# A change to a kernel

A Trainium2 kernel in Tile for eight cores. Each change is traced through the code before it is run; then its result is given, and at the end why.

## The inputs

From the reference program:

~~~python
kernel_name = 'mk_vit_tower_cls_d1_tok_img512_r4_086c2f'
~~~

The reference program's inputs, by name, type and shape, before any split over the cores:

~~~text
x: bfloat16 [64, 2, 104, 104]
cls_tok: bfloat16 [1, 1, 128]
L0_tok_gamma: bfloat16 [10, 104, 104]
L0_tok_beta: bfloat16 [10, 104, 104]
L0_tok_W: bfloat16 [128, 10, 8, 8]
L0_tok_b: bfloat16 [128]
L0_attn_Wq: bfloat16 [128, 128]
L0_attn_Wk: bfloat16 [128, 128]
L0_attn_Wv: bfloat16 [128, 128]
L0_attn_memory0: bfloat16 [128, 128]
L0_ffn_W: bfloat16 [7, 160, 160]
L0_ffn_b: bfloat16 [7, 160]
~~~

## The kernel

This version passes the check below.

~~~python
from concourse import mybir
import concourse.bass as bass
import concourse.tile as tile
import numpy as np
import ml_dtypes
from concourse.replica_groups import logical_to_physical_core_id, CoreAddress, get_dma_mask_from_physical
BF = mybir.dt.bfloat16
F32 = mybir.dt.float32
AL = mybir.AluOpType
AF = mybir.ActivationFunctionType
G = [list(range(8))]
AX = mybir.AxisListType.X
CH = [(0, 4), (4, 7), (7, 11), (11, 13)]
HALF = [(0, 7), (7, 13)]
PIECES = [(0, 4), (4, 7), (7, 13)]
GO = [0, 3, 4, 1, 2]
NPIX = 10.0 * 104 * 104
def input_shard_spec():
    return {}
def _consts():
    bf = ml_dtypes.bfloat16
    ca = np.zeros((128, 288), dtype=bf)
    for p in range(128):
        ca[p, p] = 1
    for s in range(2):
        for b in range(64):
            ca[64 * s + b, 128 + 2 * b + s] = 1
    for g in range(5):
        for c in range(2):
            for s in range(2):
                ca[g * 4 + c * 2 + s, 256 + c * 10 + g * 2 + s] = 1
    cb = np.zeros((128, 976), dtype=bf)
    for q in range(4):
        for k in range(2):
            for s in range(2):
                cb[q * 4 + k * 2 + s, (2 * q + s) * 64:(2 * q + s) * 64 + 64] = 1
    for p in range(128):
        cb[p, 512 + p % 64] = 1
        cb[p, 512 + 64 + p % 64] = 1
    cen = np.eye(128) - 1.0 / 128
    cb[:, 640:768] = cen.astype(bf)
    for b in range(64):
        cb[b, 768 + b] = 1
    cb[:, 832] = 1.0 / 128
    for q in range(4):
        for s in range(2):
            cb[:, 836 + q * 4 + s] = -1
            cb[:, 852 + q * 4 + 2 + s] = 1
    for q in range(16):
        for sx in range(2):
            cb[0, 896 + q * 4 + 2 + sx] = 1
    for c in range(2):
        for i in range(8):
            for j in range(8):
                px = c * 64 + i * 8 + j
                h = 0 if i < 4 else 1
                cb[px, 960 + h] = 1
                if j < 4:
                    cb[px, 960 + 4 + 2 + h] = 1
                else:
                    cb[px, 960 + 8 + 2 + h] = 1
    ct = np.zeros((8, 128, 144), dtype=bf)
    gm = np.ones((8, 128, 5, 13, 2), dtype=bf)
    for r in range(8):
        sr = min(2 * r, 11)
        for s in range(2):
            row = sr + s
            ok = (r <= 5) or (r == 6 and s == 1)
            for half in range(2):
                w = 1.0 if (row == 0 and half == 0) or (row == 12 and half == 1) else 2.0
                ct[r, 64 * s:64 * s + 64, half] = (1 + 2 * w) if ok else 0
                ct[r, 64 * s:64 * s + 64, 2 + half] = -w if ok else 0
            ct[r, 64 * s:64 * s + 64, 4] = 0.0 if ok else 1e30
            for c in range(2):
                for i in range(8):
                    for j in range(8):
                        px = c * 64 + i * 8 + j
                        for g in range(1, 5):
                            down = g >= 3
                            right = g in (2, 4)
                            if down and row == 0 and i < 4:
                                gm[r, px, g, :, s] = 0
                            if (not down) and row == 12 and i >= 4:
                                gm[r, px, g, :, s] = 0
                            if (not right) and j < 4:
                                gm[r, px, g, 0, s] = 0
                            if right and j >= 4:
                                gm[r, px, g, 12, s] = 0
    ct[:, :, 6:136] = gm.reshape(8, 128, 130)
    for r in range(8):
        ct[r, :, 136:136 + r] = 1
    return ca, cb, ct
def kernel(tc, ins, outs):
    nc = tc.nc
    out = outs[0]
    V, S, P, T = nc.vector, nc.scalar, nc.gpsimd, nc.tensor
    ET = mybir.EngineType
    ca_np, cb_np, ct_np = _consts()
    cad = nc.inline_tensor(ca_np, name="cad")
    cbd = nc.inline_tensor(cb_np, name="cbd")
    ctd = nc.inline_tensor(ct_np, name="ctd")
    with tc.sbuf_pool(name="sbuf", bufs=1) as pool, tc.psum_pool(name="pa", bufs=3) as ppa, tc.psum_pool(name="pb", bufs=3) as ppb, tc.psum_pool(name="pm", bufs=2) as pm:
        def sb(shape, dt, name):
            return pool.tile(shape, dt, name=name)
        def A(shape, dt, name):
            return ppa.tile(shape, dt, name=name, tag="a")
        def B(shape, dt, name):
            return ppb.tile(shape, dt, name=name, tag="b")
        def M(shape, dt, name):
            return pm.tile(shape, dt, name=name, tag="m")
        x = ins["x"][:, :, :, :].rearrange("b c i j -> b c (i j)")
        gb_in = [ins[n][:, :, :].rearrange("g i j -> g (i j)") for n in ("L0_tok_gamma", "L0_tok_beta")]
        xs = [sb([128, 8 + 1664 + 8], BF, f"xs{c}") for c in range(2)]
        xm = [t[:, 8:8 + 1664] for t in xs]
        wz = sb([128, 512], BF, "wz")
        gmr = [sb([20, 832], BF, f"gmr{k}") for k in range(2)]
        ca = sb([128, 288], BF, "ca")
        cb = sb([128, 976], BF, "cb")
        ct = sb([128, 144], BF, "ct")
        mi = sb([128, 7, 128], BF, "mi")
        W = sb([128, 640], BF, "W")
        W3 = sb([128, 4, 128], BF, "W3")
        brow = sb([1, 128], BF, "brow")
        ccol = sb([128, 1], BF, "ccol")
        crow = sb([64, 128], BF, "crow")
        wsq = sb([1, 2], F32, "wsq")
        sta = sb([128, 8, 2], F32, "sta")
        Sall = sb([128, 8, 128], BF, "Sall")
        oa = sb([128, 8, 13, 128], BF, "oa")
        o = sb([128, 13, 128], BF, "o")
        GX = {ET.PE, ET.Activation, ET.DVE, ET.Pool, ET.SP}
        def img(c, off, n):
            v = x[:, c, 0:n]
            return bass.AP(v.tensor, v.offset + off, [list(v.ap[0]), [1, n]])
        ncol = len(PIECES)
        with tc.collective(replica_groups=G, shared_outs=[sta[:], Sall[:], oa[:]], sems=2 + 2 * ncol) as cc, tc.manual_schedule(engines=GX):
            sems = cc.sems
            V.memset(xs[0][0:64, 0:424], 0.0)
            V.memset(xs[0][64:128, 0:8], 0.0)
            V.memset(xs[1][64:128, 1256:1680], 0.0)
            V.memset(xs[1][0:64, 1672:1680], 0.0)
            V.memset(xs[1][:, 0:8], 0.0)
            V.memset(xs[0][:, 1672:1680], 0.0)
            V.memset(wz[:], 0.0)
            for arm in tc.SwitchCoreId([ET.SP, ET.Activation], n=128):
                r = arm.logical % 8
                r0 = min(2 * r, 11) * 832
                D = nc.sync.dma_start
                D(out=xm[0][64:128], in_=img(0, r0 + 416, 1664))
                S.dma_start(out=gmr[0][:], in_=gb_in[0][:, r0:r0 + 1664].rearrange("g (s f) -> g s f", s=2))
                if r == 0:
                    D(out=xm[0][0:64, 416:1664], in_=img(0, r0, 1248))
                else:
                    D(out=xm[0][0:64], in_=img(0, r0 - 416, 1664))
                D(out=xm[1][0:64], in_=img(1, r0 - 416, 1664))
                n1 = 1248 if r >= 6 else 1664
                D(out=xm[1][64:128, 0:n1], in_=img(1, r0 + 416, n1))
                D(out=ct[:], in_=ctd[r])
                D(out=W[:], in_=ins["L0_tok_W"][:, :, :, :].rearrange("e c i j -> e (c i j)"))
                D(out=gmr[1][:], in_=gb_in[1][:, r0:r0 + 1664].rearrange("g (s f) -> g s f", s=2))
            P.dma_start(out=ca[:], in_=cad[:])
            nc.sync.dma_start(out=cb[:], in_=cbd[:])
            for i, n in enumerate(["L0_attn_Wq", "L0_attn_Wk", "L0_attn_Wv", "L0_attn_memory0"]):
                nc.sync.dma_start(out=W3[:, (0, 1, 3, 2)[i]], in_=ins[n][:, :])
            P.dma_start(out=crow[:], in_=ins["cls_tok"][0, :, :].broadcast_to([64, 128]))
            gt = sb([128, 5, 16, 2, 2], BF, "gt")
            V.memset(wsq[:], 1.0)
            eps7 = sb([128, 1], F32, "eps7")
            V.memset(eps7[:], 1e-7)
            V.memset(gt[:], 0.0)
            dum = M([128, 512], F32, "dum")
            def warm(n):
                for k in range(n):
                    T.matmul(dum[:], wz[:, 0:128], wz[:], start=True, stop=True)
            warm(7)
            S.activation(wsq[:, 1:2], wsq[:, 0:1], AF.Sqrt)
            ident = ca[:, 0:128]
            perm = ca[:, 128:256]
            selc = [ca[0:20, 256:266], ca[0:20, 266:276]]
            mk = cb[0:16, 0:512].rearrange("p (q b) -> p q b", b=64)
            cen = cb[:, 640:768]
            d64 = cb[:, 768:832]
            o128 = cb[:, 832:833]
            selk = [cb[:, 836:852], cb[:, 852:868]]
            krow = cb[0:1, 896:960]
            wcol = cb[:, 960:972].rearrange("p (k f) -> p k f", k=3)
            pf = sb([128, 8], F32, "pf")
            cf = sb([128, 128], F32, "cf")
            xp = sb([128, 13, 128], BF, "xp")
            xq = [sb([128, 14, 128], BF, f"xq{a}") for a in range(2)]
            def relay(eng, dst, w0, w1, row0, col0, c):
                n = w1 - w0
                base = 8 + row0 * 104 + col0 + 8 * w0
                src = xs[c][:, base:base + 7 * 104 + 8 * n]
                src = bass.AP(src.tensor, src.offset, [list(src.ap[0]), [8, n], [104, 8], [1, 8]])
                d = dst[:, w0:w1, 64 * c:64 * c + 64].rearrange("p w (i j) -> p w i j", i=8)
                (S.copy if eng is S else eng.tensor_copy)(d, src)
            gmx = [sb([20, 13, 64], BF, f"gmx{k}") for k in range(2)]
            def grelay(eng, k):
                eng.tensor_copy(gmx[k][:].rearrange("p w (i j) -> p w i j", j=8), gmr[k][:].rearrange("p (i w j) -> p w i j", i=8, w=13))
            gps = []
            def gtrans(k, gf=None):
                if gf is None:
                    gf = M([128, 160], F32, f"gps{k}")
                g = gf[:, 0:130].rearrange("p (j k) -> p j k", k=10)
                for j in range(13):
                    for c in range(2):
                        T.matmul(g[64 * c:64 * c + 64, j], gmx[k][:, j], selc[c], start=True, stop=True)
                gps.append((g, gf))
            gtm = sb([128, 5, 13, 2], BF, "gtm")
            def gview(k):
                return gps[k][0].rearrange("p j (g s) -> p g j s", s=2)
            st = sb([128, 2, 6], F32, "st")
            sqx = sb([128, 2, 128], BF, "sqx")
            (a0, b0), (a1, b1) = HALF
            grelay(P, 0)
            gtrans(0)
            warm(4)
            cls = sb([128, 64], BF, "cls")
            cst = sb([64, 8], F32, "cst")
            cj = sb([64, 128], F32, "cj")
            accs = sb([128, 2, 4], F32, "accs")
            junk = sb([128, 416], BF, "junk")
            junkv = sb([128, 416], BF, "junkv")
            for c in range(2):
                relay(V, xp, a0, b0, 4, 0, c)
                relay(V, xq[0], a0, b0 + 1, 0, -4, c)
                relay(V, xq[1], a0, b0 + 1, 8, -4, c)
                if c == 0:
                    relay(V, xp, a1, b1, 4, 0, c)
                    relay(P, xq[0], a1 + 1, b1 + 1, 0, -4, c)
                    relay(P, xq[1], a1 + 1, b1 + 1, 8, -4, c)
                    P.dma_start(out=brow[:], in_=ins["L0_tok_b"][:].unsqueeze(0))
                else:
                    relay(P, xp, a1, b1, 4, 0, c)
                    relay(P, xq[0], a1 + 1, b1 + 1, 0, -4, c)
                    relay(P, xq[1], a1 + 1, b1 + 1, 8, -4, c)
                if c == 1:
                    S.activation(sqx[:, 0:2], xp[:, 0:13:12], AF.Square)
                for h in range(2):
                    v = xs[c][:, 424 + 416 * h:840 + 416 * h]
                    i = 2 * c + h
                    if c == 0:
                        V.tensor_scalar(junkv[:], v, 1.0, 0.0, AL.mult, AL.add, accum_out=accs[:, 0, i:i + 1])
                    if c == 0:
                        S.activation(junk[:], v, AF.Square, accum_out=accs[:, 1, i:i + 1])
                if c == 0:
                    S.copy(gt[:, :, 0:13, 0, :], gview(0))
                    S.activation(cj[:], crow[:], AF.Copy, scale=1.0 / 128, accum_out=cst[:, 2:3])
                    S.activation(cj[:], crow[:], AF.Square, accum_out=cst[:, 1:2])
            V.tensor_tensor(gtm[:], gview(0), ct[:, 6:136].rearrange("p (g j s) -> p g j s", g=5, s=2), AL.mult)
            grelay(P, 1)
            P.dma_start(out=ccol[:], in_=ins["cls_tok"][0, :, :].rearrange("o e -> e o"), allow_slow_non_contiguous=True)
            gx = sb([128, 5, 13, 64, 2], BF, "gx")
            def trans(h, al, which, d):
                a, b = HALF[h]
                n = b - a
                if which == 0:
                    d[0] = al([128, n, 64, 2], BF, f"pe{h}")
                    for k in range(n):
                        T.matmul(d[0][:, k], xp[:, a + k], perm, is_transpose=True)
                else:
                    q = which - 1
                    d[which] = al([128, n + 1, 64, 2], BF, f"p{q}{h}")
                    for k in range(n + 1):
                        T.matmul(d[which][:, k], xq[q][:, a + k], perm, is_transpose=True)
            def srcs(h, d):
                n = HALF[h][1] - HALF[h][0]
                return [d[0][:, 0:n], d[2][:, 0:n], d[2][:, 1:n + 1], d[1][:, 0:n], d[1][:, 1:n + 1]]
            def gam(h, srcs, g):
                a, b = HALF[h]
                V.tensor_tensor(gx[:, g, a:b], srcs[g], gtm[:, g, a:b].unsqueeze(2).broadcast_to([128, b - a, 64, 2]), AL.mult)
            SS = sb([128, 2, 2, 128], BF, "SS")
            cv = [None] * 4
            def conv(c, al, gs):
                a, b = CH[c]
                if cv[c] is None:
                    cv[c] = al([128, b - a, 128], F32, f"cv{c}")
                for g in gs:
                    T.matmul(cv[c][:].rearrange("p j t -> p (j t)"), WT[:, g], gx[:, g, a:b].rearrange("p j b s -> p j s b"), start=(g == GO[0]), stop=False)
            d0, d1 = {}, {}
            WT = sb([128, 5, 128], BF, "WT")
            WX = sb([128, 2, 128], BF, "WX")
            MP = sb([128, 2, 128], BF, "MP")
            McT, P0cT = MP[:, 0], MP[:, 1]
            WvT = sb([128, 128], BF, "WvT")
            Y = sb([128, 2, 128], BF, "Y")
            Y2 = sb([128, 128], BF, "Y2")
            GT = sb([128, 64], BF, "GT")
            GB = sb([16, 4, 128], BF, "GB")
            vcl = sb([1, 128], BF, "vcl")
            ucl = sb([128, 64], BF, "ucl")
            scl = sb([128, 128], BF, "scl")
            ocl = sb([64, 128], BF, "ocl")
            h2c = sb([64, 128], F32, "h2c")
            ch = sb([64, 4], F32, "ch")
            cjk = sb([64, 128], F32, "cjk")
            tot = sb([128, 2], F32, "tot")
            ms = sb([128, 10], F32, "ms")
            dg = sb([128, 2, 64], BF, "dg")
            srow = sb([16, 64], BF, "srow")
            St = sb([16, 8, 64], BF, "St")
            trans(0, A, 0, d0)
            wps = M([128, 5, 128], BF, "wps")
            for g in range(5):
                T.matmul(wps[:, g], W[:, 128 * g:128 * g + 128], ident, is_transpose=True)
            trans(0, A, 1, d0)
            trans(0, A, 2, d0)
            s0 = srcs(0, d0)
            def accum(k, h):
                S.activation(junk[:], xs[1][:, 424 + 416 * h:840 + 416 * h], (AF.Copy, AF.Square)[k], accum_out=accs[:, k, 2 + h:3 + h])
            accum(1, 0)
            S.copy(WT[:], wps[:])
            accum(1, 1)
            trans(1, B, 0, d1)
            tx = M([128, 2, 2, 128], F32, "tx")
            for q in range(2):
                T.matmul(tx[:, 0, q], xp[:, 12 * q], ident, start=True, stop=True)
            for q in range(2):
                T.matmul(tx[:, 1, q], sqx[:, q], ident, start=True, stop=True)
            S.copy(SS[:], tx[:])
            accum(0, 0)
            accum(0, 1)
            trans(1, B, 1, d1)
            gtile = M([128, 160], F32, "gps1")
            sf = gtile[:, 130:138].rearrange("p (k f) -> p k f", k=2)
            for k in range(2):
                for q in range(2):
                    T.matmul(sf[:, k], SS[:, k, q], wcol[:, q + 1], start=(q == 0), stop=(q == 1))
            trans(1, B, 2, d1)
            gtrans(1, gtile)
            s1 = srcs(1, d1)
            S.copy(gt[:, :, 0:13, 1, :], gview(1))
            tps = M([128, 2, 128], BF, "tps")
            T.matmul(tps[:, 0], W3[:, 2], ident, is_transpose=True)
            T.matmul(tps[:, 1], W3[:, 3], ident, is_transpose=True)
            S.copy(WX[:], tps[:])
            for g in GO:
                gam(0, s0, g)
            conv(0, A, GO[0:3])
            gam(1, s1, GO[0])
            V.tensor_copy(pf[:], ct[:, 0:8])
            P.tensor_tensor(cst[:, 4:5], cst[:, 2:3], cst[:, 2:3], AL.mult)
            P.tensor_scalar(cst[:, 3:4], cst[:, 1:2], 1.0 / 128, 1e-5, AL.mult, AL.add)
            P.tensor_tensor(cst[:, 5:6], cst[:, 3:4], cst[:, 4:5], AL.subtract)
            V.reciprocal(cst[:, 5:6], cst[:, 5:6])
            P.tensor_scalar(cst[:, 6:7], cst[:, 5:6], 64.0, None, AL.mult)
            V.tensor_tensor(st[:, :, 4:6], sf[:, :, 2:4], pf[:, 2:4].unsqueeze(1).broadcast_to([128, 2, 2]), AL.mult)
            V.tensor_tensor(st[:, :, 0:4].rearrange("p k (c h) -> p k c h", c=2), accs[:].rearrange("p k (c h) -> p k c h", c=2), pf[:, 0:2].unsqueeze(1).unsqueeze(1).broadcast_to([128, 2, 2, 2]), AL.mult)
            sp = sb([128, 2], F32, "sp")
            V.tensor_reduce(sp[:], st[:], AX, AL.add)
            P.tensor_scalar(cf[:], cb[:, 512:640], 1.0 / NPIX, None, AL.mult)
            cc.remote_dma_broadcast_einops(sta[:], sp[:], remote_sem=sems[0], repeat="R p f -> S p R f")
            for g in GO[1:5]:
                gam(1, s1, g)
            P.tensor_copy(cls[:], ccol[:].broadcast_to([128, 64]))
            P.tensor_tensor(mi[:], ident.unsqueeze(1).broadcast_to([128, 7, 128]), ct[:, 136:143].unsqueeze(2).broadcast_to([128, 7, 128]), AL.mult)
            GTp = M([128, 64], F32, "GTp")
            for g in range(5):
                T.matmul(GTp[:], WT[:, g], gt[:, g].rearrange("p j k s -> p (j k s)"), start=(g == 0), stop=False)
            T.matmul(GTp[:], brow[:], krow, start=False, stop=True)
            S.copy(GT[:], GTp[:])
            conv(0, A, GO[3:4])
            GBp = M([16, 4, 128], BF, "GBp")
            for c, (a, b) in enumerate(CH):
                T.matmul(GBp[:, c], GT[:, 4 * a:4 * a + 16], ident, is_transpose=True)
            S.copy(GB[:], GBp[:])
            conv(0, A, GO[4:5])
            mps = M([128, 2, 128], F32, "mps")
            T.matmul(mps[:, 0], W3[:, 0], W3[:, 1], start=True, stop=True)
            T.matmul(mps[:, 1], W3[:, 0], WX[:, 0], start=True, stop=True)
            S.copy(Y[:], mps[:])
            conv(1, A, GO[0:3])
            cc.wait_inc(sems[0], 16, acquire=[sta[:]])
            V.tensor_reduce(tot[:], sta[:].rearrange("p r k -> p k r"), AX, AL.add)
            sps = M([128, 512], F32, "sps")
            def fill(k):
                for _ in range(k):
                    T.matmul(sps[:, 320:512], wz[:, 0:128], wz[:, 0:192], start=True, stop=True)
            T.matmul(sps[:, 0:2], cf[:], tot[:], start=True, stop=True)
            S.activation(ms[:, 8:9], sps[:, 0:1], AF.Square)
            S.activation(ms[:, 2:3], sps[:, 1:2], AF.Identity, bias=eps7[:])
            S.copy(ms[:, 0:1], sps[:, 0:1])
            S.activation(ms[:, 1:2], ms[:, 8:9], AF.Sqrt, bias=ms[:, 2:3], scale=-1.0)
            V.tensor_scalar(dg[:, 0], d64, ms[:, 0:1], None, AL.mult)
            V.tensor_scalar(dg[:, 1], d64, ms[:, 1:2], None, AL.mult)
            conv(1, A, GO[3:5])
            mp2 = M([128, 3, 128], F32, "mp2")
            T.matmul(mp2[:, 0], Y[:, 0], cen, start=True, stop=True)
            T.matmul(mp2[:, 1], cen, Y[:, 1], start=True, stop=True)
            T.matmul(mp2[:, 2], cen, WX[:, 1], start=True, stop=True)
            for k in range(2):
                T.matmul(sps[0:16, 64:128], selk[k], dg[:, k], start=(k == 0), stop=(k == 1))
            S.activation(WvT[:], mp2[:, 2], AF.Copy, scale=0.01)
            S.copy(srow[:], sps[0:16, 64:128])
            S.copy(Y2[:], mp2[:, 0])
            S.copy(P0cT, mp2[:, 1])
            conv(2, A, GO[0:4])
            V.tensor_tensor(St[:], mk, srow[:].unsqueeze(1).broadcast_to([16, 8, 64]), AL.mult)
            V.tensor_tensor(ms[:, 3:4], ms[:, 1:2], ms[:, 1:2], AL.mult)
            V.scalar_tensor_tensor(ms[:, 5:6], ms[:, 3:4], 1e-5, pf[:, 4:5], AL.mult, AL.add)
            V.reciprocal(ms[:, 7:8], ms[:, 3:4])
            epc = ms[:, 5:6]
            hX = sb([128, 13, 128], BF, "hX")
            Ux = sb([128, 13, 128], BF, "Ux")
            sq = sb([128, 13, 128], BF, "sq")
            ht = sb([128, 13, 128], BF, "ht")
            hz = sb([128, 13, 128], BF, "hz")
            vv = sb([128, 13, 128], BF, "vv")
            t1 = sb([128, 13], F32, "t1")
            t2 = sb([128, 13], F32, "t2")
            e2 = sb([128, 13], F32, "e2")
            vs = sb([128, 13], F32, "vs")
            rsd = sb([128, 13], F32, "rsd")
            zd = sb([128, 13], F32, "zd")
            Fb = sb([128, 3, 2, 128], BF, "Fb")
            St_b = sb([128, 128], BF, "St_b")
            T0b = sb([128, 128], BF, "T0b")
            def corr(c):
                n = CH[c][1] - CH[c][0]
                T.matmul(cv[c][:].rearrange("p j t -> p (j t)"), GB[:, c], St[:, 0:2 * n], start=False, stop=True)
            corr(0)
            corr(1)
            conv(2, A, GO[4:5])
            corr(2)
            mp3 = M([128, 128], F32, "mp3")
            T.matmul(mp3[:], Y2[:], cen, start=True, stop=True)
            T.matmul(sps[0:1, 128:256], ccol[:], WvT[:], start=True, stop=True)
            stb = B([128, 512], F32, "stb")
            stp = stb[:, 0:26].rearrange("p (k j) -> p k j", k=2)
            vp = [None] * 4
            tp = [None] * 2
            def tok(c):
                a, b = CH[c]
                for j in range(a, b):
                    T.matmul(tp[c // 2][:, j - CH[c // 2 * 2][0]], hX[:, j], ident, is_transpose=True)
                for j in range(a, b):
                    T.matmul(vp[c][:, j - a], hX[:, j], WvT[:], start=True, stop=True)
            def stats(c):
                a, b = CH[c]
                for j in range(a, b):
                    T.matmul(stp[:, 0, j:j + 1], hX[:, j], o128, start=True, stop=True)
                for j in range(a, b):
                    T.matmul(stp[:, 1, j:j + 1], sq[:, j], o128, start=True, stop=True)
            def chain(a, b):
                S.activation(t1[:, a:b], stp[:, 0, a:b], AF.Square)
                V.scalar_tensor_tensor(t2[:, a:b], stp[:, 1, a:b], epc, t1[:, a:b], AL.add, AL.subtract)
                V.reciprocal(vs[:, a:b], t2[:, a:b])
            def vsc(c):
                a, b = CH[c]
                V.tensor_tensor(vv[:, a:b], vp[c][:], vs[:, a:b].unsqueeze(2).broadcast_to([128, b - a, 128]), AL.mult)
            def hte(eng, c):
                a, b = CH[c]
                q0 = CH[c // 2 * 2][0]
                (S.copy if eng is S else V.tensor_copy)(ht[:, a:b], tp[c // 2][:, a - q0:b - q0])
            def facc(c):
                a, b = CH[c]
                for j in range(a, b):
                    for s in range(2 if c < 3 else 1):
                        T.matmul(Fp[s][:], ht[64 * s:64 * s + 64, j], vv[64 * s:64 * s + 64, j], start=(j == 0), stop=(j == b - 1), skip_group_check=True)
            def tacc(c):
                a, b = CH[c]
                for j in range(a, b):
                    T.matmul(Tp[:, 0:128], ht[:, j], vv[:, j], start=(j == 0), stop=(j == 12))
            def uproj(c, al):
                a, b = CH[c]
                up = al([128, b - a, 128], F32, f"up{c}")
                T.matmul(up[:].rearrange("p j t -> p (j t)"), McT, hX[:, a:b].rearrange("p j t -> p (j t)"), start=True, stop=True)
                return up
            def hxe(eng, c):
                a, b = CH[c]
                (S.copy if eng is S else V.tensor_copy)(hX[:, a:b], cv[c][:])
            def sqe(eng, c):
                a, b = CH[c]
                if eng is S:
                    S.activation(sq[:, a:b], cv[c][:], AF.Square)
                else:
                    eng.tensor_tensor(sq[:, a:b], hX[:, a:b], hX[:, a:b], AL.mult)
            pos = [None] * 4
            offm = {}
            scal = [A, A, A]
            def scores(grps, eng):
                ncols = sum((CH[c][1] - CH[c][0] - jj) * 64 for c, jj in grps)
                nm = f"{grps[0][0]}_{grps[0][1]}"
                scp = A([128, ncols], F32, f"scp{nm}")
                scs = sb([128, ncols], BF, f"scs{nm}")
                off = 0
                for c, jj in grps:
                    a, b = CH[c]
                    n = b - a
                    w = (n - jj) * 64
                    for s in range(2):
                        T.matmul(scp[64 * s:64 * s + 64, off:off + w], hX[:, a + jj, 64 * s:64 * s + 64], Ux[:, a + jj:b, 64 * s:64 * s + 64], start=True, stop=True)
                    for q in range(jj, n):
                        offm[(c, jj, q)] = (scs, off + 64 * (q - jj))
                    off += w
                (S.copy if eng is S else V.tensor_copy)(scs[:], scp[:])
            def base_(c, al):
                a, b = CH[c]
                n = b - a
                po = al([128, n, 128], F32, f"po{c}")
                pos[c] = po
                for j in range(n):
                    T.matmul(po[:, j], hX[:, a + j], P0cT, start=(j == 0), stop=False)
            def fbase(c):
                a, b = CH[c]
                for j in range(b - a):
                    for s in range(2):
                        T.matmul(pos[c][64 * s:64 * s + 64, j], Ux[:, a + j, 64 * s:64 * s + 64], Fb[:, c - 1, s], start=False, stop=False)
            def apply_(c):
                a, b = CH[c]
                for j in range(b - a):
                    for jj in range(j + 1):
                        scs, off = offm[(c, jj, j)]
                        for s in range(2):
                            T.matmul(pos[c][64 * s:64 * s + 64, j], scs[64 * s:64 * s + 64, off:off + 64], vv[64 * s:64 * s + 64, a + jj], start=False, stop=False)
            def resid(c):
                a, b = CH[c]
                T.matmul(pos[c][:].rearrange("p j t -> p (j t)"), ident, hz[:, a:b].rearrange("p j t -> p (j t)"), start=False, stop=False)
            Pb = sb([128, 2, 128], BF, "Pb")
            bn = sb([128, 13, 6], F32, "bn")
            f = sb([128, 8, 13], F32, "f")
            sm = sb([128, 13, 2], F32, "sm")
            def pfin(c):
                a, b = CH[c]
                for j in range(b - a):
                    for s in range(2):
                        T.matmul(pos[c][64 * s:64 * s + 64, j], Ux[:, a + j, 64 * s:64 * s + 64], Pb[:, s], start=False, stop=(j == b - a - 1))
            def bstat(c):
                a, b = CH[c]
                return [lambda j=j: V.bn_stats(bn[:, j], pos[c][:, j - a]) for j in range(a, b)]
            def small(a, b):
                q = slice(a, b)
                return [
                    lambda: V.tensor_tensor(f[:, 1, q], bn[:, q, 1], bn[:, q, 4], AL.subtract),
                    lambda: V.tensor_tensor(sm[:, q], bn[:, q, 1:3], bn[:, q, 4:6], AL.add),
                    lambda: V.scalar_tensor_tensor(f[:, 1, q], f[:, 1, q], 32.0, f[:, 1, q], AL.mult, AL.mult),
                    lambda: V.tensor_tensor(f[:, 3, q], sm[:, q, 1], e2[:, q], AL.add),
                    lambda: V.tensor_tensor(f[:, 3, q], f[:, 3, q], f[:, 1, q], AL.add),
                    lambda: V.reciprocal(f[:, 3, q], f[:, 3, q]),
                    lambda: S.activation(f[:, 4, q], f[:, 3, q], AF.Sqrt, scale=128.0)]
            def small2(a, b):
                q = slice(a, b)
                return [
                    lambda: V.scalar_tensor_tensor(f[:, 5, q], sm[:, q, 0], -0.5, f[:, 4, q], AL.mult, AL.mult),
                    lambda: V.tensor_tensor(f[:, 4, q], f[:, 4, q], rsd[:, q], AL.add)]
            def fin(c, engs):
                a, b = CH[c]
                for j in range(b - a):
                    A_, B_ = f[:, 4, a + j:a + j + 1], f[:, 5, a + j:a + j + 1]
                    if engs[j] is S:
                        S.activation(o[:, a + j], pos[c][:, j], AF.Identity, bias=B_, scale=A_)
                    else:
                        V.tensor_scalar(o[:, a + j], pos[c][:, j], A_, B_, AL.mult, AL.add)
            def run(*ls):
                ls = [list(l) for l in ls]
                while any(ls):
                    for l in ls:
                        if l:
                            l.pop(0)()
            def chain0(a, b):
                V.tensor_copy(t1[:, a:b], stp[:, 0, a:b])
                V.scalar_tensor_tensor(t1[:, a:b], t1[:, a:b], -1.0, t1[:, a:b], AL.mult, AL.mult)
            def chain(a, b):
                V.scalar_tensor_tensor(t2[:, a:b], stp[:, 1, a:b], epc, t1[:, a:b], AL.add, AL.add)
                V.reciprocal(vs[:, a:b], t2[:, a:b])
            def means(c):
                for j in range(*CH[c]):
                    T.matmul(stp[:, 0, j:j + 1], hX[:, j], o128, start=True, stop=True)
            def sqs(c):
                for j in range(*CH[c]):
                    T.matmul(stp[:, 1, j:j + 1], sq[:, j], o128, start=True, stop=True)
            def hzv(a, b):
                V.tensor_tensor(hz[:, a:b], ht[:, a:b], zd[:, a:b].unsqueeze(2).broadcast_to([128, b - a, 128]), AL.mult)
            hxe(S, 0)
            hxe(S, 1)
            S.copy(McT, mp3[:])
            hxe(S, 2)
            S.activation(vcl[:], sps[0:1, 128:256], AF.Copy, scale=cst[0:1, 6:7])
            sqe(V, 0)
            sqe(V, 1)
            sqe(P, 2)
            means(0)
            chain0(0, 4)
            tp[0] = A([128, 7, 128], BF, "tpA")
            vp[0] = A([128, 4, 128], F32, "vp0")
            tok(0)
            sqs(0)
            chain(0, 4)
            T.matmul(sps[:, 256:320], McT, cls[:], start=True, stop=True)
            T.matmul(sps[:, 320:448], crow[0:1], vcl[:], start=True, stop=True)
            S.copy(ucl[:], sps[:, 256:320])
            S.copy(scl[:], sps[:, 320:448])
            conv(3, B, GO)
            corr(3)
            means(1)
            sqs(1)
            chain0(4, 7)
            vsc(0)
            chain(4, 7)
            hxe(S, 3)
            sqe(P, 3)
            vp[1] = A([128, 3, 128], F32, "vp1")
            tok(1)
            hte(S, 0)
            hte(S, 1)
            vsc(1)
            means(2)
            tp[1] = B([128, 6, 128], BF, "tpB")
            vp[2] = B([128, 4, 128], F32, "vp2")
            tok(2)
            sqs(2)
            vp[3] = stb[:, 256:512].rearrange("p (j e) -> p j e", j=2)
            tok(3)
            means(3)
            sqs(3)
            chain0(7, 13)
            chain(7, 13)
            hte(S, 2)
            hte(S, 3)
            Tp = M([128, 512], F32, "Tp")
            def tfill(k):
                for _ in range(k):
                    T.matmul(Tp[:, 128:512], wz[:, 0:128], wz[:, 0:384], start=False, stop=False)
            tacc(0)
            up0 = uproj(0, A)
            Fp = [M([128, 128], F32, "Fp0"), A([128, 128], F32, "Fp1")]
            facc(0)
            tacc(1)
            tfill(2)
            vsc(2)
            for j in (11, 12):
                S.activation(vv[:, j], vp[3][:, j - 11], AF.Copy, scale=vs[:, j:j + 1])
            S.copy(Fb[:, 0, 0], Fp[0][:])
            S.copy(Fb[:, 0, 1], Fp[1][:])
            S.copy(Ux[:, 0:4], up0[:])
            tacc(2)
            tacc(3)
            S.copy(St_b[:], Tp[:, 0:128])
            cc.remote_dma_broadcast_einops(Sall[:], St_b[:], remote_sem=sems[1], repeat="R p f -> S p R f")
            facc(1)
            V.tensor_copy(Fb[:, 1, 0], Fp[0][:])
            V.tensor_copy(Fb[:, 1, 1], Fp[1][:])
            up1 = uproj(1, A)
            base_(0, B)
            S.activation(zd[:], t2[:], AF.Sqrt, scale=ms[:, 7:8])
            up2 = uproj(2, A)
            facc(2)
            S.copy(Fb[:, 2, 0], Fp[0][:])
            S.copy(Fb[:, 2, 1], Fp[1][:])
            V.tensor_copy(Ux[:, 4:7], up1[:])
            scores([(0, 0), (0, 1)], S)
            hzv(0, 4)
            scores([(0, 2), (0, 3)], V)
            for j in range(7, 13):
                P.tensor_scalar(hz[:, j], ht[:, j], zd[:, j:j + 1], None, AL.mult)
            resid(0)
            facc(3)
            S.copy(T0b[:], Fp[0][:])
            apply_(0)
            V.tensor_copy(Ux[:, 7:11], up2[:])
            S.activation(cst[:, 7:8], cst[:, 5:6], AF.Sqrt)
            S.activation(rsd[:], vs[:], AF.Sqrt)
            V.tensor_scalar(e2[:], t2[:], 1.28e-3, None, AL.mult)
            hzv(4, 7)
            pxp = M([128, 128], F32, "pxp")
            T.matmul(pxp[:], ident, scl[:], start=True, stop=False)
            cp2 = M([64, 128], F32, "cp2")
            T.matmul(cp2[:], cls[:], P0cT, start=True, stop=False)
            T.matmul(cp2[:], ucl[:], scl[:], start=False, stop=True)
            V.scalar_tensor_tensor(h2c[:], cp2[:], cst[:, 7:8], crow[:], AL.mult, AL.add)
            cb6 = sb([64, 6], F32, "cb6")
            V.bn_stats(cb6[:], h2c[:])
            V.bn_aggr(ch[:, 0:2], cb6[:])
            P.tensor_scalar(ch[:, 1:2], ch[:, 1:2], 1e-5, None, AL.add)
            cc.wait_inc(sems[1], 16, acquire=[Sall[:]])
            for k in range(7):
                T.matmul(pxp[:], mi[:, k], Sall[:, k], start=False, stop=(k == 6))
            S.copy(Pb[:, 0], pxp[:])
            V.tensor_tensor(Pb[:, 1], pxp[:], T0b[:], AL.add)
            V.reciprocal(ch[:, 1:2], ch[:, 1:2])
            S.activation(ch[:, 2:3], ch[:, 1:2], AF.Sqrt)
            P.tensor_tensor(ch[:, 3:4], ch[:, 0:1], ch[:, 2:3], AL.mult)
            P.tensor_scalar(ch[:, 2:3], ch[:, 2:3], 1.0, None, AL.add)
            P.tensor_scalar(ocl[:], h2c[:], ch[:, 2:3], ch[:, 3:4], AL.mult, AL.subtract)
            scores([(1, 0), (1, 1), (1, 2)], S)
            pfin(0)
            base_(1, B)
            resid(1)
            up3 = uproj(3, A)
            S.copy(Ux[:, 11:13], up3[:])
            fbase(1)
            apply_(1)
            pfin(1)
            scores([(2, 0), (2, 1)], S)
            base_(2, B)
            resid(2)
            scores([(2, 2), (2, 3), (3, 0), (3, 1)], S)
            fbase(2)
            apply_(2)
            pfin(2)
            base_(3, A)
            resid(3)
            fbase(3)
            apply_(3)
            pfin(3)
            b1 = bstat(1)
            b2 = bstat(2)
            b3 = bstat(3)
            run(bstat(0))
            run(small(0, 4))
            run(b1)
            run(small2(0, 4))
            fin(0, [S, S, S, S])
            run(small(4, 7), b2[:1])
            run(b2[1:])
            run(small2(4, 7))
            fin(1, [V, V, V])
            run(b3)
            run(small(7, 13))
            run(small2(7, 13))
            fin(2, [S, S, S, S])
            fin(3, [V, V])
            outv = out[:, :, :]
            for arm in tc.SwitchCoreId([ET.Pool, ET.SP], n=128):
                me = arm.logical % 8
                base = arm.logical - me
                tgt = logical_to_physical_core_id(base, 0)
                if me == 0:
                    cc.wait_entry_barrier(synchronizes=[oa[:]])
                    def store(eng, src, r0, r1, a, b):
                        if r0 == 6:
                            eng.dma_start(out=outv[:, 157 + a:157 + b, :], in_=src[64:128, a:b])
                            return
                        ov = outv[:, 0:1, :]
                        dims = [[13 * 128, 2], [170 * 128, 64]]
                        if r1 > r0 + 1:
                            dims.append([26 * 128, r1 - r0])
                        dst = bass.AP(ov.tensor, ov.offset + (1 + 26 * r0 + a) * 128, dims + [[1, (b - a) * 128]])
                        eng.dma_start(out=dst, in_=src)
                    def own(k):
                        a, b = PIECES[k]
                        store(nc.sync, o[:, a:b].rearrange("p t e -> p (t e)"), 0, 1, a, b)
                    own(0)
                    own(1)
                    for k, (a, b) in enumerate(PIECES):
                        for far in range(2):
                            rs = [1, 2, 3] if not far else [4, 5, 6]
                            tot_inc = 0
                            for r in rs:
                                m = get_dma_mask_from_physical(logical_to_physical_core_id(base + r, 0), tgt)
                                tot_inc += bin(m).count("1")
                            cc.wait_inc(sems[2 + 2 * k + far], tot_inc, acquire=[oa[:, rs[0]:rs[-1] + 1, a:b]])
                            for r in rs:
                                store(P if r in (3, 5, 6) else nc.sync, oa[:, r] if r == 6 else oa[:, r, a:b].rearrange("p t e -> p (t e)"), r, r + 1, a, b)
                        if k == 0:
                            own(2)
                    nc.sync.dma_start(out=outv[:, 0, :], in_=ocl[:])
                elif me <= 6:
                    far = 1 if me >= 4 else 0
                    myp = logical_to_physical_core_id(arm.logical, 0)
                    pa = CoreAddress.from_physical(tgt)
                    mask = get_dma_mask_from_physical(myp, tgt)
                    for k, (a, b) in enumerate(PIECES):
                        cc.remote_dma(oa[:, me, a:b], o[:, a:b], remote_sem=sems[2 + 2 * k + far], pid=pa.pnc, routing_id=pa.rid, dma_engine_mask=mask)
~~~

## The check

Each version is built for the chip and then run in the instruction-level simulator with its race detector on. The run must end, and the outputs must be finite and agree with the reference within bounds. A version can fail by a data race, a semaphore race, a deadlock, NaN or inf, wrong values, a read of memory that it has not written, or a refusal by the build. The simulator fills memory that was never written with NaN and refuses most reads of bytes that still belong to an earlier tile. Tile gives a tile its slot at its first write; tiles of one tag take their slots in the order in which the code first writes them, while other ready work may be reordered; a deadlock over slots is found when the kernel is built.

## Change 1, to the kernel above

~~~diff
--- before.py
+++ after.py
@@ -574,48 +574,47 @@
                 V.tensor_tensor(hz[:, a:b], ht[:, a:b], zd[:, a:b].unsqueeze(2).broadcast_to([128, b - a, 128]), AL.mult)
             hxe(S, 0)
             hxe(S, 1)
-            S.copy(McT, mp3[:])
-            hxe(S, 2)
-            S.activation(vcl[:], sps[0:1, 128:256], AF.Copy, scale=cst[0:1, 6:7])
             sqe(V, 0)
             sqe(V, 1)
-            sqe(P, 2)
             means(0)
-            chain0(0, 4)
+            means(1)
+            conv(3, B, GO)
+            corr(3)
+            hxe(S, 2)
+            S.copy(McT, mp3[:])
+            S.activation(vcl[:], sps[0:1, 128:256], AF.Copy, scale=cst[0:1, 6:7])
+            chain0(0, 7)
+            sqs(0)
+            sqs(1)
+            sqe(V, 2)
+            chain(0, 7)
+            hxe(S, 3)
             tp[0] = A([128, 7, 128], BF, "tpA")
             vp[0] = A([128, 4, 128], F32, "vp0")
+            vp[1] = A([128, 3, 128], F32, "vp1")
             tok(0)
-            sqs(0)
-            chain(0, 4)
+            sqe(V, 3)
+            tok(1)
+            vsc(0)
+            hte(S, 0)
+            hte(S, 1)
             T.matmul(sps[:, 256:320], McT, cls[:], start=True, stop=True)
             T.matmul(sps[:, 320:448], crow[0:1], vcl[:], start=True, stop=True)
             S.copy(ucl[:], sps[:, 256:320])
             S.copy(scl[:], sps[:, 320:448])
-            conv(3, B, GO)
-            corr(3)
-            means(1)
-            sqs(1)
-            chain0(4, 7)
-            vsc(0)
-            chain(4, 7)
-            hxe(S, 3)
-            sqe(P, 3)
-            vp[1] = A([128, 3, 128], F32, "vp1")
-            tok(1)
-            hte(S, 0)
-            hte(S, 1)
-            vsc(1)
             means(2)
+            means(3)
+            sqs(2)
+            sqs(3)
+            chain0(7, 13)
+            chain(7, 13)
             tp[1] = B([128, 6, 128], BF, "tpB")
             vp[2] = B([128, 4, 128], F32, "vp2")
             tok(2)
-            sqs(2)
             vp[3] = stb[:, 256:512].rearrange("p (j e) -> p j e", j=2)
             tok(3)
-            means(3)
-            sqs(3)
-            chain0(7, 13)
-            chain(7, 13)
+            vsc(1)
+            vsc(2)
             hte(S, 2)
             hte(S, 3)
             Tp = M([128, 512], F32, "Tp")
@@ -627,8 +626,6 @@
             Fp = [M([128, 128], F32, "Fp0"), A([128, 128], F32, "Fp1")]
             facc(0)
             tacc(1)
-            tfill(2)
-            vsc(2)
             for j in (11, 12):
                 S.activation(vv[:, j], vp[3][:, j - 11], AF.Copy, scale=vs[:, j:j + 1])
             S.copy(Fb[:, 0, 0], Fp[0][:])
@@ -663,6 +660,8 @@
             S.activation(rsd[:], vs[:], AF.Sqrt)
             V.tensor_scalar(e2[:], t2[:], 1.28e-3, None, AL.mult)
             hzv(4, 7)
+            up3 = uproj(3, A)
+            S.copy(Ux[:, 11:13], up3[:])
             pxp = M([128, 128], F32, "pxp")
             T.matmul(pxp[:], ident, scl[:], start=True, stop=False)
             cp2 = M([64, 128], F32, "cp2")
@@ -683,40 +682,35 @@
             P.tensor_tensor(ch[:, 3:4], ch[:, 0:1], ch[:, 2:3], AL.mult)
             P.tensor_scalar(ch[:, 2:3], ch[:, 2:3], 1.0, None, AL.add)
             P.tensor_scalar(ocl[:], h2c[:], ch[:, 2:3], ch[:, 3:4], AL.mult, AL.subtract)
+            pfin(0)
+            run(bstat(0))
             scores([(1, 0), (1, 1), (1, 2)], S)
-            pfin(0)
+            scores([(2, 0), (2, 1)], S)
+            scores([(2, 2), (2, 3), (3, 0), (3, 1)], S)
+            run(small(0, 4))
             base_(1, B)
             resid(1)
-            up3 = uproj(3, A)
-            S.copy(Ux[:, 11:13], up3[:])
             fbase(1)
             apply_(1)
             pfin(1)
-            scores([(2, 0), (2, 1)], S)
+            run(small2(0, 4))
+            fin(0, [S, S, S, S])
+            run(bstat(1))
+            run(small(4, 7))
             base_(2, B)
             resid(2)
-            scores([(2, 2), (2, 3), (3, 0), (3, 1)], S)
             fbase(2)
             apply_(2)
             pfin(2)
+            run(small2(4, 7))
+            fin(1, [S, S, S])
             base_(3, A)
             resid(3)
             fbase(3)
             apply_(3)
             pfin(3)
-            b1 = bstat(1)
-            b2 = bstat(2)
-            b3 = bstat(3)
-            run(bstat(0))
-            run(small(0, 4))
-            run(b1)
-            run(small2(0, 4))
-            fin(0, [S, S, S, S])
-            run(small(4, 7), b2[:1])
-            run(b2[1:])
-            run(small2(4, 7))
-            fin(1, [V, V, V])
-            run(b3)
+            run(bstat(2))
+            run(bstat(3))
             run(small(7, 13))
             run(small2(7, 13))
             fin(2, [S, S, S, S])
~~~

### Trace

1. The hunks in order.
   - Hunk 1 regroups the token phase. `means(0)`, `means(1)`, `conv(3, B, GO)` and `corr(3)` come first, and `chain0` and `chain` run over 0..7 instead of 0..4 and 4..7. `sqe` of chunks 2 and 3 moves from P to V. `tok(0)` and `tok(1)` become adjacent, and `means`/`sqs`/`chain` of 7..13 precede `tok(2)`. `vsc(1)` and `vsc(2)` follow `tok(3)`. It touches tags "a" (cv0-2, tpA, vp0, vp1), "b" (stb, cv3, tpB, vp2) and "m" (mp3, sps).
   - Hunk 2 drops `tfill(2)` and the old `vsc(2)`, which touch Tp and vv.
   - Hunk 3 puts `up3 = uproj(3, A)` and its copy to `Ux[:, 11:13]` before `pxp`.
   - Hunk 4 interleaves `bstat`, `small`, `small2` and `fin` with the output chunks. It issues three `scores` groups together, and `fin(1)` goes to S. It touches po0-po3, the scp tiles, bn, sm, f and o.

2. Tag "a" has three banks. Before hunk 1, cv0, cv1 and cv2 fill them. Could `tok(0)` ask for a bank whose holder is released only later on the same engine?
   - tpA is written first, then vp0, then vp1 in `tok(1)`.
   - The releasing reads are `hxe(S, 0)`, `hxe(S, 1)` and `hxe(S, 2)`, since `sqe` on V reads hX and not cv. All three precede `tok(0)` in the code.
   - On S, `hxe(S, 2)` needs only `corr(2)`, issued earlier on PE.
   - Three releases therefore meet three requests, and there is no cycle.

3. Tag "b" holds pe1, p01 and p11, read by `gam(1, s1, g)` long before.
   - The new first writes are stb in `means(0)`, cv3 in `conv(3, B, GO)`, tpB in `tok(2)` and vp2 in `tok(2)`.
   - stb stays live, because `vp[3] = stb[:, 256:512]`. Does vp2 then find a bank?
   - cv3's only evacuation is `hxe(S, 3)`, and it is issued before `tok(0)`. S reaches it after the `vcl` activation, which needs `sps[0:1, 128:256]` (written before `means(0)`) and `cst[0:1, 6:7]` (from P, much earlier).
   - vp2 takes cv3's bank. Later po0 can take tpB's bank, or vp2's after `vsc(2)`.
   - The tag order is still stb, cv3, tpB, vp2, po0, po1, po2, and each later holder has its release in front of it.

4. Engine cycles across hunk 1, followed by hand.
   - PE: means 0 and 1, conv 3, corr 3, sqs 0 and 1, tok 0, tok 1, the two sps products, means 2 and 3, sqs 2 and 3, tok 2, tok 3.
   - V: sqe 0, sqe 1, chain0(0,7), sqe 2, chain(0,7), sqe 3, vsc 0, chain0(7,13), chain(7,13), vsc 1, vsc 2.
   - S: hxe 0, 1, 2, McT, vcl, hxe 3, hte 0, hte 1, ucl, scl, hte 2, hte 3.
   - `sqs(0)` on PE waits for sqe 0 on V, which waits for hxe 0. `chain0(0, 7)` waits for means(1), already passed on PE. `sqs(2)` waits for V's sqe 2 and `sqs(3)` for V's sqe 3; V reaches both without needing PE beyond `sqs(1)`. `vsc(0)` waits for `tok(0)`, ahead of `means(2)` on PE.
   - Every wait points backward in the code order, so no cycle forms.

5. The stb bank: does a `start=True` in one column spoil another? The Trainium skill's PSUM page says the first matmul of a group clears the bank's written bits but not the data. Each stp column is a single start-and-stop matmul, so nothing accumulates there. `tok(3)` writes columns 256..511 after `chain(7, 13)` is issued, also with start and stop. PE writes and V or S reads of this one tile fall under Tile's bank tracking, so they are ordered.

6. Are values complete before use? `chain0(0, 7)` copies stp row 0 for j=0..6, after means 0 (0..3) and 1 (4..6). `chain(0, 7)` reads stp row 1 after sqs 0 and 1. For 7..12, means 2 and 3 and sqs 2 and 3 precede both. `vsc(1)` reads vs[4:7] and vp1, `vsc(2)` reads vs[7:11] and vp2, and j=11,12 use vs from the same chain. `tacc(1)` comes after `vsc(1)`, and `tacc(2)` after `vsc(2)`. `McT` is copied before its product with `cls`. V reads hX in SBUF with bf16 output for the moved `sqe`, which is legal. Nothing is left unfilled.

7. Tag "m": Tp and Fp0 need the banks of mp3 and sps. mp3 is freed by `S.copy(McT, mp3[:])`, and sps by the `scl` copy. Both precede `tacc(0)`. Dropping `tfill` leaves Tp columns 128..511 unwritten; the only read is `S.copy(St_b[:], Tp[:, 0:128])`, whose group starts at j=0 and ends at j=12. That gap is harmless.

8. Hunk 3 and tag "a": tpA, vp0 and vp1 are followed by up0, Fp1 and up1.
   - tpA is freed by hte 0 and 1, vp0 by vsc 0, vp1 by vsc 1. up2 takes up0's bank after `S.copy(Ux[:, 0:4], up0[:])`.
   - scp0_0 takes up1's bank after the V copy. scp0_2 takes Fp1's, whose last use is the `Fb[:, 2, 1]` copy, because `facc(3)` runs s=0 only.
   - up3 then takes up2's bank. Its reader `V.tensor_copy(Ux[:, 7:11], up2[:])` is written before `uproj(3, A)`. V gets there after `hzv` and the scp0_2 copy, neither behind up3.

9. Hunk 4: scp1_0, scp2_0 and scp2_2 each have an S copy, and S runs them before the Sqrt of `small(0, 4)`. Could S stall on V while PE needs S?
   - V's small(0,4) needs `bstat(0)`, which needs `pfin(0)`, ahead on PE. Scores 2 and 3 read Ux[7:13], all copied.
   - po3 in "a" needs a freed scp bank. po1 and po2 take two banks of "b" while po0 holds the third until `fin(0)`. There is no fourth request.

10. Is each `bstat(c)` after the group's end? `bstat(0)` follows `pfin(0)`, `bstat(1)` follows `pfin(1)`, and `bstat(2)` and `bstat(3)` follow `pfin(3)`. The last write to each po precedes its read. `small` reads e2 and `small2` reads rsd, both written whole before `pxp`. In `fin(1, [S, S, S])`, f columns 4..6 come from `small2(4, 7)`, just before it. o[:, 0:4], o[:, 4:7] and o[:, 7:13] are all written before the sends.

11. Semaphores: neither `cc.wait_inc` call, the broadcasts, nor the piece counts change. The `sems[1]` wait still stands between the send of St_b and the `Sall` matmuls. The moved up3 work in front of it reads nothing of `Sall`.

12. Weighing. No fault was met. The riskiest new access is vp2's first write while stb and tpB hold the other "b" banks; it is closed by `hxe(S, 3)` standing before `tok(0)`. Next comes up3's earlier bank, closed by the Ux[7:11] copy. The forecast is a pass, with the same arithmetic in another order.

Verdict before the run: it passes the check (chance of passing: 88 in 100).

### Result

The version passed the check.

## Why change 1 passed

A near version deadlocked:

~~~text
concourse.bass_interp.DeadlockException: Deadlock detected!
Tile Fp0_1587 (needed by I-1589, InstMatmult from kernel.py::460) is waiting for a slot of tag 'm' of pool 'pm' (bufs=2); all of that tag's slots are held by Tp_1580, sps_1433.
If the tiles on a line above must be live at the same time, raise bufs= for their tag or give some of them another tag.
Core 0, ins I-1590, InstMatmult from kernel.py::460 deadlocked waiting for instruction I-1589, InstMatmult from kernel.py::460 to start in instruction I-1590
Core 0, ins I-1591, InstMatmult from kernel.py::460 deadlocked waiting for instruction I-1590, InstMatmult from kernel.py::460 to start in instruction I-1591
[cut]
~~~

From that version to this one:

~~~diff
--- before.py
+++ after.py
@@ -599,4 +599,8 @@
             hte(S, 0)
             hte(S, 1)
+            T.matmul(sps[:, 256:320], McT, cls[:], start=True, stop=True)
+            T.matmul(sps[:, 320:448], crow[0:1], vcl[:], start=True, stop=True)
+            S.copy(ucl[:], sps[:, 256:320])
+            S.copy(scl[:], sps[:, 320:448])
             means(2)
             means(3)
@@ -614,6 +618,4 @@
             hte(S, 2)
             hte(S, 3)
-            T.matmul(sps[:, 256:320], McT, cls[:], start=True, stop=True)
-            T.matmul(sps[:, 320:448], crow[0:1], vcl[:], start=True, stop=True)
             Tp = M([128, 512], F32, "Tp")
             def tfill(k):
@@ -634,6 +636,4 @@
             S.copy(St_b[:], Tp[:, 0:128])
             cc.remote_dma_broadcast_einops(Sall[:], St_b[:], remote_sem=sems[1], repeat="R p f -> S p R f")
-            S.copy(ucl[:], sps[:, 256:320])
-            S.copy(scl[:], sps[:, 320:448])
             facc(1)
             V.tensor_copy(Fb[:, 1, 0], Fp[0][:])
~~~

Tag "m" has `bufs=2`. After `mp3` is freed by `S.copy(McT, mp3[:])`, `sps` still holds the other slot. `Tp` takes the first in `tacc(0)`, so `Fp0`, first written in `facc(0)`, needs the slot of `sps`. That slot comes free only after the last reader, `S.copy(scl[:], sps[:, 320:448])`. Here both `sps` products and both copies stand right after `hte(S, 1)`, ahead of `Tp`, with nothing behind them needed.

In the near version the two copies stand after the `St_b` broadcast. On S they are behind `S.copy(Fb[:, 0, 0], Fp[0][:])`, which needs `facc(0)` on PE, which waits for a slot. The other holder, `Tp`, is read by `S.copy(St_b[:], Tp[:, 0:128])` after `tacc(3)`, itself behind `facc(0)` on PE. Neither slot can be released, and the message says just this: `Fp0_1587` waits for tag 'm', held by `Tp_1580, sps_1433`. The named holders and the slot count come from the message; the queue cycle follows from the code order.

The original kernel had the same protection: its `ucl` and `scl` copies also stood before `Tp`. This deadlock is found at build time, so nothing reached a chip.

The trace in hindsight. The forecast was right. Step 7 decided it: `Tp` and `Fp0` need the slots of `mp3` and `sps`, and the `McT` and `scl` copies stand ahead of `tacc(0)`. It gave the order but did not follow the S-to-PE cycle that a later `scl` copy makes. Step 12 ranked `vp2` in tag "b" first, whereas the near version's run shows the tight place in tag "m". Step 8's bank-by-bank assignments rest on a guess about which free slot Tile picks, though the releases it lists stand. The result settles the open slot questions in tags "a", "b" and "m" for the build and simulator.

To carry over. When a regrouping moves the last read of a long-lived PSUM tile, count the slots of its tag and check that this read does not sit, on its engine, behind work that needs the tag's next tile.
